# A change to a kernel

A Trainium2 kernel in Tile for eight cores. Each change is traced through the code before it is run; then its result is given, and at the end why.

## The inputs

From the reference program:

~~~python
kernel_name = 'mk_prb_d1_jaxref_r2_1632b0'
~~~

The reference program's inputs, by name, type and shape, before any split over the cores:

~~~text
L0_attn_x: bfloat16 [8, 1024, 512]
L0_attn_wq: bfloat16 [512, 16, 32]
L0_attn_wk: bfloat16 [512, 16, 32]
L0_attn_wv: bfloat16 [512, 16, 32]
L0_attn_wo: bfloat16 [512, 512]
L0_attn_omega: bfloat16 [128, 32]
L0_attn_ln1_g: bfloat16 [512]
L0_attn_ln1_b: bfloat16 [512]
L0_attn_w1: bfloat16 [512, 2048]
L0_attn_b1: bfloat16 [2048]
L0_attn_w2: bfloat16 [2048, 512]
L0_attn_b2: bfloat16 [512]
L0_attn_ln2_g: bfloat16 [512]
L0_attn_ln2_b: bfloat16 [512]
L0_ffn_W_r: bfloat16 [512, 512]
L0_ffn_W_k: bfloat16 [512, 512]
L0_ffn_W_v: bfloat16 [512, 512]
L0_ffn_mu_r: bfloat16 [512]
L0_ffn_mu_k: bfloat16 [512]
~~~

## The kernel

This version passes the check below.

~~~python
import contextlib
import math
import numpy as np
import ml_dtypes
from concourse import bass, mybir
from concourse.libnrt import PhysicalAddress, get_dma_mask_from_physical, logical_to_physical_core_id
BF = mybir.dt.bfloat16
F32 = mybir.dt.float32
ACT = mybir.ActivationFunctionType
ALU = mybir.AluOpType
AX = mybir.AxisListType
S, D, H, K, M, FF = 1024, 512, 16, 32, 128, 2048
NT = S // 128
NC4 = D // 128
KA = K + 1
NARM = 256
def input_shard_spec():
    return {"L0_attn_x": (("core_a", "core_b", "hbm"), None, None)}
def _consts():
    p = np.arange(128)
    ident = np.eye(128)
    sel = np.zeros((128, 4, 128))
    for c in range(4):
        sel[(p % 16) == 4 * c + p // 32, c, :] = 1.0
    return np.concatenate([ident, sel.reshape(128, 512)], axis=1).astype(ml_dtypes.bfloat16)
def kernel(tc, ins, outs):
    nc = tc.nc
    out = outs[0]
    ins = {k: v[tuple(slice(None) for _ in v.shape)] for k, v in ins.items()}
    x = ins["L0_attn_x"]
    cst_d = nc.inline_tensor(_consts(), name="cst_tbl")
    sc = float(K) ** -0.25
    epsq = 1e-6 * math.sqrt(M)
    with (
        tc.tile_pool(name="w", bufs=1) as wp,
        tc.tile_pool(name="a", bufs=1) as ap_,
        tc.tile_pool(name="t", bufs=3) as tp,
        tc.tile_pool(name="sm", bufs=4) as sp,
        tc.tile_pool(name="ps", bufs=1, space=bass.MemoryType.PSUM) as ps,
        contextlib.ExitStack() as exitstack,
    ):
        NB = {"pj": 2, "tr": 1, "pk": 1}
        def bank(name, tag, shape=(128, 512), dt=F32):
            return ps.tile(list(shape), dt, name=name, tag=tag, bufs=NB[tag])
        cur = {}
        def ka(name, shape=(128, 512), dt=F32):
            return cur["pool"].tile(list(shape), dt, name=name, tag="ka", bufs=4)
        def phase(name):
            return tc.tile_pool(name=name, bufs=1, space=bass.MemoryType.PSUM)
        x_sb = ap_.tile([128, NT, D], BF, name="x_sb")
        xr_ = x[0].rearrange("(i p) d -> p i d", p=128)
        cst = wp.tile([128, 640], BF, name="cst")
        jnk = wp.tile([128, 1], F32, name="jnk")
        nc.gpsimd.memset(jnk[:], 1.0)
        mh = wp.tile([128, NT], F32, name="mh")
        nc.gpsimd.memset(mh[:], -0.5)
        nc.gpsimd.tensor_tensor(jnk[:], jnk[:], mh[:, 0:1], ALU.pow)
        wqkv = wp.tile([128, 3, 4, D], BF, name="wqkv", tag="wA")
        wk, wv, wq = wqkv[:, 0], wqkv[:, 1], wqkv[:, 2]
        om_l = wp.tile([128, 4, K], BF, name="om_l")
        vec = wp.tile([32, 128], BF, name="vec")
        f2 = lambda a: a.rearrange("d h k -> d (h k)")
        wap = lambda a: a.rearrange("(a p) n -> p a n", p=128)
        nc.sync.dma_start(out=x_sb[:, 0:1], in_=xr_[:, 0:1])
        nc.scalar.dma_start(out=x_sb[:, 1:2], in_=xr_[:, 1:2])
        nc.sync.dma_start(out=x_sb[:, 2:4], in_=xr_[:, 2:4])
        nc.scalar.dma_start(out=cst[:], in_=cst_d[:, :])
        nc.sync.dma_start(out=x_sb[:, 4:6], in_=xr_[:, 4:6])
        nc.sync.dma_start(out=x_sb[:, 6:8], in_=xr_[:, 6:8])
        nc.scalar.dma_start(out=om_l[:], in_=ins["L0_attn_omega"].unsqueeze(1).to_broadcast([128, 4, K]))
        nc.sync.dma_start(out=wk, in_=wap(f2(ins["L0_attn_wk"])))
        nc.sync.dma_start(out=wv, in_=wap(f2(ins["L0_attn_wv"])))
        nc.sync.dma_start(out=wq, in_=wap(f2(ins["L0_attn_wq"])))
        o = 0
        vec2 = wp.tile([4, 128], BF, name="vec2")
        for nm in ("L0_ffn_mu_r", "L0_ffn_mu_k", "L0_attn_ln1_g", "L0_attn_ln1_b", "L0_attn_b2", "L0_attn_b1"):
            a = ins[nm]
            n = min(a.shape[0] // 128, 12)
            nc.sync.dma_start(out=vec[o:o + n, :], in_=a.rearrange("(a p) -> a p", p=128)[0:n])
            o += n
        nc.sync.dma_start(out=vec2[:], in_=ins["L0_attn_b1"].rearrange("(a p) -> a p", p=128)[12:16])
        r4 = lambda name: tp.tile([128, 4, 512], BF, name=name, tag="r4", bufs=4)
        wk_r, wr_r, wv_r = r4("wk_r"), r4("wr_r"), r4("wv_r")
        for t_, nm in ((wk_r, "W_k"), (wr_r, "W_r"), (wv_r, "W_v")):
            nc.sync.dma_start(out=t_[:], in_=wap(ins["L0_ffn_" + nm]))
        wo = wp.tile([128, 4, D], BF, name="wo")
        nc.sync.dma_start(out=wo[:], in_=wap(ins["L0_attn_wo"]))
        w1 = wp.tile([128, 4, FF], BF, name="w1")
        nc.sync.dma_start(out=w1[:], in_=wap(ins["L0_attn_w1"]))
        g2b = wp.tile([128, D], BF, name="g2b")
        lb2b = wp.tile([128, D], BF, name="lb2b")
        nc.sync.dma_start(out=g2b[:], in_=ins["L0_attn_ln2_g"].partition_broadcast(128))
        nc.sync.dma_start(out=lb2b[:], in_=ins["L0_attn_ln2_b"].partition_broadcast(128))
        ident = cst[:, 0:128]
        sel = cst[:, 128:640].rearrange("p (c m) -> p c m", c=4)
        def rstd_of(mv, n, eps):
            ve = sp.tile([128, n], F32, name="ve", tag=f"ve{n}")
            nc.vector.tensor_scalar(ve[:], mv[:, :, 1], eps, None, ALU.add)
            rs = sp.tile([128, n], F32, name="rs", tag=f"rs{n}")
            nc.gpsimd.tensor_tensor(rs[:], ve[:], mh[:, 0:n], ALU.pow)
            return rs
        xn = ap_.tile([128, NT, D], BF, name="xn")
        xnZ = ap_.tile([128, NC4, S + 2], BF, name="xnZ")
        xnT, xpT = xnZ[:, :, 2:S + 2], xnZ[:, :, 1:S + 1]
        omB = wp.tile([128, 4, 128], BF, name="omB")
        omT = wp.tile([128, 128], BF, name="omT")
        bones = wp.tile([128, 4], BF, name="bones")
        epsw = wp.tile([128, 128], BF, name="epsw")
        vA = ap_.tile([128, NT, H, KA], BF, name="vA", tag="vA")
        nc.gpsimd.memset(omB[:], 0.0)
        nc.gpsimd.memset(bones[:], 0.0)
        nc.gpsimd.memset(epsw[:], epsq)
        nc.gpsimd.memset(xnZ[:, :, 0:2], 0.0)
        for j in range(4):
            nc.gpsimd.memset(bones[32 * j:32 * j + 32, j:j + 1], 1.0)
        nc.gpsimd.memset(vA[:, :, :, K:KA], 1.0)
        omB_ = omB[:].rearrange("p a m -> p (a m)")
        ln = {}
        def ln0_stats(i):
            mv = sp.tile([128, 1, 2], F32, name="mv", tag="mv1")
            st = sp.tile([128, 6], F32, name="st", tag="st")
            nc.vector.bn_stats(st[:], x_sb[:, i])
            nc.vector.bn_aggr(mv[:, 0], st[:])
            ln[i] = mv, rstd_of(mv, 1, 1e-5)
        def ln0_norm(i):
            mv, rs = ln[i]
            nc.vector.tensor_scalar(xn[:, i], x_sb[:, i], mv[:, 0, 0:1], rs[:, 0:1], ALU.subtract, ALU.mult)
            tr = ka("xnt", (128, 4, 128), BF)
            for c in range(4):
                nc.tensor.transpose(tr[:, c], xn[:, i, 128 * c:128 * c + 128], ident)
            nc.scalar.copy(xnT[:, :, 128 * i:128 * i + 128], tr[:])
        def constants():
            tr = bank("omt", "tr", (128, 128), BF)
            nc.tensor.transpose(tr[:], om_l[:].rearrange("p a k -> p (a k)"), ident)
            nc.vector.tensor_copy(omT[:], tr[:])
            for j in range(4):
                nc.vector.tensor_copy(omB[32 * j:32 * j + 32, j, :], omT[32 * j:32 * j + 32, :])
        qT = ap_.tile([128, 4, S], BF, name="qT")
        qsq = ap_.tile([128, NT, 4, 4], F32, name="qsq")
        kS, kT, nsq = {}, {}, {}
        qS = {}
        def proj(w, c, hf, dst, sqd, eng):
            p = bank("proj", "pj")
            t = slice(512 * hf, 512 * hf + 512)
            for kk in range(4):
                nc.tensor.matmul(p[:], w[:, kk, 128 * c:128 * c + 128], xnT[:, kk, t], start=kk == 0, stop=kk == 3)
            if eng is nc.scalar:
                nc.scalar.activation(dst[:, t], p[:], ACT.Copy, scale=sc)
            else:
                nc.vector.tensor_scalar(dst[:, t], p[:], sc, None, ALU.mult)
            nc.gpsimd.tensor_tensor(sqd[:, t], dst[:, t], dst[:, t], ALU.mult)
        def square_sums(src, hf, dst):
            sq = bank("sq", "tr", (128, 4, 4))
            for i in range(4):
                t = 512 * hf + 128 * i
                nc.tensor.matmul(sq[:, i], src[:, t:t + 128], bones[:], start=True, stop=True)
            nc.vector.tensor_scalar(dst, sq[:], -0.5, None, ALU.mult)
        def k_proj(c, hf):
            if hf == 0:
                kT[c] = tp.tile([128, S], BF, name="kT", tag="kT", bufs=2)
                kS[c] = tp.tile([128, S], BF, name="kS", tag="kS", bufs=2)
                nsq[c] = sp.tile([128, NT, 4], F32, name="nsq", tag="nsq")
            proj(wk, c, hf, kT[c], kS[c], nc.scalar)
            square_sums(kS[c], hf, nsq[c][:, 4 * hf:4 * hf + 4])
        def q_proj(c, hf):
            qS = tp.tile([128, S], BF, name="qS", tag="qS", bufs=1)
            proj(wq, c, hf, qT[:, c], qS, nc.vector)
            square_sums(qS, hf, qsq[:, 4 * hf:4 * hf + 4, c])
        def v_proj(i):
            p = bank("vp", "pj")
            for kk in range(4):
                nc.tensor.matmul(p[:], xnT[:, kk, 128 * i:128 * i + 128], wv[:, kk], start=kk == 0, stop=kk == 3)
            if i % 2:
                nc.vector.tensor_copy(vA[:, i, :, 0:K], p[:].rearrange("p (h k) -> p h k", k=K))
            else:
                nc.scalar.copy(vA[:, i, :, 0:K], p[:].rearrange("p (h k) -> p h k", k=K))
            if i == 0:
                nc.gpsimd.tensor_copy(vs[:], vA[:, 0])
            else:
                nc.gpsimd.tensor_tensor(vs[:], vs[:], vA[:, i], ALU.add)
        kv = ap_.tile([128, H, KA], BF, name="kv")
        vs = ap_.tile([128, H, KA], BF, name="vs")
        acc = {}
        def k_step(c, i):
            if i == 0:
                acc[c] = bank("acc", "pk", (128, 4, KA))
            p = ka("k1")[:]
            nc.tensor.matmul(p, kT[c][:, 128 * i:128 * i + 128], omB_, start=True, stop=True)
            nb = sp.tile([128, 4], F32, name="nb", tag="nb")
            nc.vector.reduce_max(nb[:], p.rearrange("p (a m) -> p a m", a=4), axis=AX.X, negate=True)
            nc.vector.tensor_tensor(nb[:], nb[:], nsq[c][:, i], ALU.add)
            e = tp.tile([128, 4, M], BF, name="e", tag="e")
            for j in range(4):
                nc.scalar.activation(e[:, j], p[:, 128 * j:128 * j + 128], ACT.Exp, bias=nb[:, j:j + 1])
            for j in range(4):
                nc.tensor.matmul(acc[c][:, j], e[:, j], vA[:, i, 4 * c + j], start=i == 0 and j == 0, stop=False,
                                 skip_group_check=True)
            if i == NT - 1:
                nc.tensor.matmul(acc[c][:], epsw[:], vs[:, 4 * c:4 * c + 4], start=False, stop=True,
                                 skip_group_check=True)
                nc.vector.tensor_copy(kv[:, 4 * c:4 * c + 4], acc[c][:])
        mxq = ap_.tile([128, NT, 4, 4], F32, name="mxq")
        def q_max(c, i):
            p = ka("q1")[:] if i < 4 else bank("q1", "pj")[:]
            nc.tensor.matmul(p, qT[:, c, 128 * i:128 * i + 128], omB_, start=True, stop=True)
            nc.vector.reduce_max(mxq[:, i, c], p.rearrange("p (a m) -> p a m", a=4), axis=AX.X, negate=True)
        def q_bias(hf):
            i0 = 4 * hf
            nb = sp.tile([128, 4, 16], F32, name="nb16", tag="nb16", bufs=2)
            nc.vector.tensor_tensor(nb[:], qsq[:, i0:i0 + 4].rearrange("p t a b -> p t (a b)"),
                                    mxq[:, i0:i0 + 4].rearrange("p t a b -> p t (a b)"), ALU.add)
            hl = sp.tile([128, 4, 4, 2, 16], BF, name="hl", tag="hl", bufs=2)
            nbb = nb[:].unsqueeze(2).to_broadcast([128, 4, 4, 16])
            nc.vector.tensor_copy(hl[:, :, :, 0], nbb)
            nc.vector.tensor_tensor(hl[:, :, :, 1], nbb, hl[:, :, :, 0], ALU.subtract)
            tr = bank("bTt", "tr", (128, 4, 128), BF)
            for i in range(4):
                nc.tensor.transpose(tr[:, i], hl[:, i].rearrange("p a b c -> p (a b c)"), ident)
            bT = tp.tile([128, 512], BF, name="bT", tag="bT", bufs=2)
            nc.vector.tensor_copy(bT[:], tr[:].rearrange("p a b -> p (a b)"))
            return bT
        def q_exp(hf, eT, bT, c):
            t0 = 512 * hf
            KA4 = cur["pool"].tile([128, 4, 512], F32, name="q2", tag="q2", bufs=1)
            for j in range(4):
                r = slice(32 * j, 32 * j + 32)
                nc.tensor.matmul(KA4[:, j], omT[r, :], qT[r, c, t0:t0 + 512], start=True, stop=False)
            for j in range(4):
                r = slice(32 * j, 32 * j + 32)
                nc.tensor.matmul(KA4[:, j], sel[r, c], bT[r, :], start=False, stop=True)
            nc.scalar.activation(eT[:, 4 * c:4 * c + 4], KA4[:], ACT.Exp)
        def e_tile():
            return tp.tile([128, H, 512], BF, name="eT", tag="big", bufs=2)
        vecT = wp.tile([128, 36], F32, name="vecT")
        muR, muK, g1, b1c, b2c, bff = (vecT[:, 0:4], vecT[:, 4:8], vecT[:, 8:12], vecT[:, 12:16], vecT[:, 16:20],
                                       vecT[:, 20:36])
        def vectors():
            tr = bank("vct", "tr", (128, 36), BF)
            nc.tensor.transpose(tr[:, 0:32], vec[:], ident[0:32, 0:32])
            nc.tensor.transpose(tr[:, 32:36], vec2[:], ident[0:4, 0:4])
            nc.vector.tensor_copy(vecT[:], tr[:])
        aTs, xhs, x1Ts, x1bs = {}, {}, {}, {}
        def at1(ti, eT):
            sl = slice(128 * (ti % 4), 128 * (ti % 4) + 128)
            att = tp.tile([128, H, K], BF, name="att", tag="att", bufs=2)
            for g in range(2):
                nm = ka("nm", (128, 8, KA))
                nc.tensor.matmul(nm[:], epsw[:], kv[:, 8 * g:8 * g + 8], start=True, stop=False,
                                 skip_group_check=True)
                for h in range(8):
                    nc.tensor.matmul(nm[:, h], eT[:, 8 * g + h, sl], kv[:, 8 * g + h], start=False, stop=h == 7,
                                     skip_group_check=True)
                rd = sp.tile([128, 8], F32, name="rd", tag="rd")
                nc.vector.reciprocal(rd[:], nm[:, :, K])
                nc.vector.tensor_tensor(att[:, 8 * g:8 * g + 8], nm[:, :, 0:K],
                                        rd[:].unsqueeze(2).to_broadcast([128, 8, K]), ALU.mult)
            tr = bank("att_t", "tr", (128, 4, 128), BF)
            for c in range(4):
                nc.tensor.transpose(tr[:, c], att[:, 4 * c:4 * c + 4].rearrange("p a b -> p (a b)"), ident)
            aT = tp.tile([128, 4, 128], BF, name="aT", tag="aT", bufs=2)
            nc.vector.tensor_copy(aT[:], tr[:])
            aTs[ti] = aT
        def at2(ti):
            aT = aTs[ti]
            y = bank("wo", "pk")
            nc.tensor.matmul(y[:], ident, xn[:, ti], start=True, stop=False)
            for c in range(4):
                nc.tensor.matmul(y[:], aT[:, c], wo[:, c], start=False, stop=c == 3)
            st = sp.tile([128, 6], F32, name="st", tag="st")
            mv = sp.tile([128, 1, 2], F32, name="mv1", tag="mv1")
            nc.vector.bn_stats(st[:], y[:])
            nc.vector.bn_aggr(mv[:, 0], st[:])
            rs = rstd_of(mv, 1, 1e-6)
            xh = tp.tile([128, D], BF, name="xh", tag="xh", bufs=2)
            nmr = sp.tile([128, 1], F32, name="nmr", tag="nmr")
            nc.vector.scalar_tensor_tensor(nmr[:], mv[:, 0, 0:1], -1.0, rs[:], ALU.mult, ALU.mult)
            nc.scalar.activation(xh[:], y[:], ACT.Identity, bias=nmr[:], scale=rs[:])
            xhs[ti] = xh
        def at3(ti):
            hf = ti // 4
            if ti % 4 == 0:
                x1Ts[hf], x1bs[hf] = r4("x1T"), r4("x1b")
            sl = slice(128 * (ti % 4), 128 * (ti % 4) + 128)
            tr = bank("xh_t", "tr", (128, 4, 128), BF)
            for c in range(4):
                nc.tensor.transpose(tr[:, c], xhs[ti][:, 128 * c:128 * c + 128], ident)
            x1T, x1b = x1Ts[hf], x1bs[hf]
            for c in range(4):
                nc.vector.tensor_scalar(x1T[:, c, sl], tr[:, c], g1[:, c:c + 1], b1c[:, c:c + 1], ALU.mult, ALU.add)
            if ti % 4 == 3:
                for c in range(4):
                    nc.gpsimd.tensor_scalar(x1b[:, c], x1T[:, c], b2c[:, c:c + 1], 0.0, ALU.add, ALU.add)
        gTs = {}
        def f1(hf, f):
            if f == 0:
                gTs[hf] = tp.tile([128, 16, 512], BF, name="gT", tag="big", bufs=2)
            x1T, gT = x1Ts[hf], gTs[hf]
            p = bank("w1", "pj")[:] if hf == 0 else ka("w1")[:]
            for kk in range(4):
                nc.tensor.matmul(p, w1[:, kk, 128 * f:128 * f + 128], x1T[:, kk], start=kk == 0, stop=kk == 3)
            nc.scalar.activation(gT[:, f], p, ACT.Gelu, bias=bff[:, f:f + 1])
        def f2nd(ti, send):
            hf = ti // 4
            gT, x1b = gTs[hf], x1bs[hf]
            sl = slice(128 * (ti % 4), 128 * (ti % 4) + 128)
            y = bank("w2", "pj")
            nc.tensor.matmul(y[:], gT[:, 0, sl], w2[:, 0], start=True, stop=False, skip_group_check=True)
            for c in range(4):
                nc.tensor.matmul(y[:, 128 * c:128 * c + 128], x1b[:, c, sl], ident, start=False, stop=False,
                                 skip_group_check=True)
            for f in range(1, 16):
                nc.tensor.matmul(y[:], gT[:, f, sl], w2[:, f], start=False, stop=f == 15, skip_group_check=True)
            st = sp.tile([128, 6], F32, name="st", tag="st")
            mv = sp.tile([128, 1, 2], F32, name="mv1", tag="mv1")
            nc.vector.bn_stats(st[:], y[:])
            nc.vector.bn_aggr(mv[:, 0], st[:])
            rs = rstd_of(mv, 1, 1e-6)
            z = tp.tile([128, D], BF, name="z", tag="z", bufs=2)
            nc.vector.tensor_scalar(z[:], y[:], mv[:, 0, 0:1], rs[:], ALU.subtract, ALU.mult)
            nc.vector.tensor_tensor(z[:], z[:], g2b[:], ALU.mult)
            send(ti, z)
        F = x_sb
        xrT = ap_.tile([128, 4, S], BF, name="xrT")
        xkT = ap_.tile([128, 4, S], BF, name="xkT")
        WkT = wp.tile([128, 4, D], BF, name="WkT")
        WrT = wp.tile([128, 4, D], BF, name="WrT")
        WvT = wp.tile([128, 4, D], BF, name="WvT")
        kacts = {}
        def w_tr(t, w, hb):
            tr = bank("wT", "pj", (128, 2, 4, 128), BF)
            for c in range(2):
                for dch in range(4):
                    cc = 2 * hb + c
                    nc.tensor.transpose(tr[:, c, dch], w[:, dch, 128 * cc:128 * cc + 128], ident)
            src = tr[:].rearrange("p c d m -> p c (d m)")
            nc.vector.tensor_copy(t[:, 2 * hb:2 * hb + 2], src)
        def mix(c):
            dT = tp.tile([128, S], BF, name="dT", tag="dT", bufs=1)
            nc.gpsimd.tensor_tensor(dT[:], xnT[:, c], xpT[:, c], ALU.subtract)
            nc.vector.scalar_tensor_tensor(xkT[:, c], dT[:], muK[:, c:c + 1], xpT[:, c], ALU.mult, ALU.add)
            nc.vector.scalar_tensor_tensor(xrT[:, c], dT[:], muR[:, c:c + 1], xpT[:, c], ALU.mult, ALU.add)
        def rw_k(hf, dch):
            if not kacts:
                both = ap_.tile([128, 2, 4, 512], BF, name="kact", tag="vA")
                kacts[0], kacts[1] = both[:, 0], both[:, 1]
            p = bank("rk", "pj")
            t0 = 512 * hf
            for kk in range(4):
                nc.tensor.matmul(p[:], WkT[:, kk, 128 * dch:128 * dch + 128], xkT[:, kk, t0:t0 + 512],
                                 start=kk == 0, stop=kk == 3)
            rl = tp.tile([128, 512], BF, name="rl", tag="rl", bufs=2)
            nc.scalar.activation(rl[:], p[:], ACT.Relu, scale=math.sqrt(0.5))
            nc.vector.tensor_tensor(kacts[hf][:, dch], rl[:], rl[:], ALU.mult)
        def rw_o(ti):
            kact = kacts[ti // 4]
            sl = slice(128 * (ti % 4), 128 * (ti % 4) + 128)
            p = bank("rr", "pj")
            for kk in range(4):
                nc.tensor.matmul(p[:], xrT[:, kk, 128 * ti:128 * ti + 128], WrT[:, kk], start=kk == 0, stop=kk == 3)
            th = tp.tile([128, D], BF, name="th", tag="th", bufs=2)
            nc.scalar.activation(th[:], p[:], ACT.Tanh, scale=0.5)
            p = bank("rv", "pj")
            for kk in range(4):
                nc.tensor.matmul(p[:], kact[:, kk, sl], WvT[:, kk], start=kk == 0, stop=kk == 3)
            fo = tp.tile([128, D], BF, name="fo", tag="fo", bufs=2)
            nc.vector.scalar_tensor_tensor(fo[:], th[:], 1.0, p[:], ALU.add, ALU.mult)
            nc.gpsimd.tensor_tensor(fo[:], fo[:], x_sb[:, ti], ALU.add)
            nc.gpsimd.tensor_tensor(F[:, ti], fo[:], lb2b[:], ALU.add)
        land = nc.dram_tensor("land", [8, S, D], BF)
        fin = ap_.tile([128, 4, D], BF, name="fin")
        ENG = mybir.EngineType
        with phase("ph_k") as cur["pool"]:
            with tc.manual_schedule(engines={ENG.PE, ENG.Activation, ENG.DVE, ENG.Pool}):
                for i in range(NT + 1):
                    if i < NT:
                        ln0_stats(i)
                    if i > 0:
                        ln0_norm(i - 1)
                    if i == 5:
                        constants()
                        k_proj(0, 0)
                k_proj(0, 1)
            for i in range(NT):
                v_proj(i)
                k_step(0, i)
                if i in (3, 5):
                    k_proj(1, i // 2 - 1)
            qs = []
            for c in range(4):
                qs += [(q_proj, c, 0)] + [(q_max, c, i) for i in range(4)]
            done = 0
            for c in range(1, 4):
                for i in range(NT):
                    k_step(c, i)
                    if c < 3 and i in (2, 4):
                        k_proj(c + 1, i // 2 - 1)
                    n = len(qs) * (8 * (c - 1) + i + 1) // 24
                    while done < n:
                        f, a, b = qs[done]
                        f(a, b)
                        done += 1
        vectors()
        eT0, eT1 = e_tile(), e_tile()
        with phase("ph_q") as cur["pool"]:
            bT0 = q_bias(0)
            for c in range(4):
                q_exp(0, eT0, bT0, c)
                q_proj(c, 1)
                for i in range(4, 8):
                    q_max(c, i)
                mix(c)
            w2 = wp.tile([128, 16, D], BF, name="w2", tag="wA")
            nc.sync.dma_start(out=w2[:], in_=wap(ins["L0_attn_w2"]))
            bT1 = q_bias(1)
            for t_, w_ in ((WkT, wk_r), (WrT, wr_r), (WvT, wv_r)):
                w_tr(t_, w_, 0)
                w_tr(t_, w_, 1)
            for c in range(4):
                q_exp(1, eT1, bT1, c)
                rw_k(0, c)
        cur["pool"] = exitstack.enter_context(phase("ph_a"))
        for i in range(4):
            at1(i, eT0)
            if i >= 1:
                at2(i - 1)
            if i >= 2:
                at3(i - 2)
            rw_k(1, i)
        at2(3)
        at3(2)
        rw_o(0)
        rw_o(1)
        at3(3)
        rw_o(2)
        rw_o(3)
        for i in range(4, 8):
            at1(i, eT1)
            for f in range(4 * i - 16, 4 * i - 12):
                f1(0, f)
            if i >= 5:
                at2(i - 1)
            if i >= 6:
                at3(i - 2)
        at2(7)
        at3(6)
        at3(7)
        for i in range(4, 8):
            rw_o(i)
        with tc.collective(replica_groups=[list(range(8))], shared_outs=[land[:, :, :]], sems=6) as cc:
            PIECE = {1: (0, 2), 3: (2, 2), 4: (4, 1), 5: (5, 1), 6: (6, 1), 7: (7, 1)}
            order = sorted(PIECE)
            def send(ti, z):
                f_ = fin[:, ti % 4]
                nc.vector.tensor_tensor(f_, z[:], F[:, ti], ALU.add)
                if ti not in PIECE:
                    return
                g = order.index(ti)
                u0, un = PIECE[ti]
                f = fin[:, u0 % 4:u0 % 4 + un]
                rows = slice(128 * u0, 128 * (u0 + un))
                nc.sync.dma_start(out=out[0, rows, :].rearrange("(u p) d -> p u d", p=128), in_=f)
                for arm in tc.SwitchCoreId([mybir.EngineType.Pool, mybir.EngineType.SP], n=NARM):
                    rank = arm.logical % 8
                    if rank == 0:
                        cc.wait_entry_barrier(synchronizes=[])
                        cc.wait_inc(cc.sems[g], 80, acquire=[land[:, rows, :]])
                        nc.sync.dma_start(out=out[1:8, rows, :].rearrange("r s d -> r (s d)"),
                                          in_=land[1:8, rows, :].rearrange("r s d -> r (s d)"))
                        continue
                    dst = logical_to_physical_core_id(arm.logical % 128 - rank, arm.node_id_4, trn_type="TRN2")
                    pa = PhysicalAddress.from_phys(dst)
                    cc.remote_dma(land[rank, rows, :].rearrange("(u p) d -> p u d", p=128), f,
                                  remote_sem=cc.sems[g], pid=pa.pnc, routing_id=pa.rid,
                                  dma_engine_mask=get_dma_mask_from_physical(arm.pa.phys, dst))
            for hf in range(2):
                for f in range(16):
                    f1(hf, f)
                for i in range(4):
                    f2nd(4 * hf + i, send)
~~~

## The check

Each version is built for the chip and then run in the instruction-level simulator with its race detector on. The run must end, and the outputs must be finite and agree with the reference within bounds. A version can fail by a data race, a semaphore race, a deadlock, NaN or inf, wrong values, a read of memory that it has not written, or a refusal by the build. The simulator fills memory that was never written with NaN and refuses most reads of bytes that still belong to an earlier tile. Tile gives a tile its slot at its first write; tiles of one tag take their slots in the order in which the code first writes them, while other ready work may be reordered; a deadlock over slots is found when the kernel is built.

## Change 1, to the kernel above

~~~diff
--- before.py
+++ after.py
@@ -43,8 +43,8 @@
         def bank(name, tag, shape=(128, 512), dt=F32):
             return ps.tile(list(shape), dt, name=name, tag=tag, bufs=NB[tag])
         cur = {}
-        def ka(name, shape=(128, 512), dt=F32):
-            return cur["pool"].tile(list(shape), dt, name=name, tag="ka", bufs=4)
+        def ka(name, shape=(128, 512), dt=F32, tag="ka", n=4):
+            return cur["pool"].tile(list(shape), dt, name=name, tag=tag, bufs=n)
         def phase(name):
             return tc.tile_pool(name=name, bufs=1, space=bass.MemoryType.PSUM)
         x_sb = ap_.tile([128, NT, D], BF, name="x_sb")
@@ -68,8 +68,8 @@
         nc.sync.dma_start(out=x_sb[:, 4:6], in_=xr_[:, 4:6])
         nc.sync.dma_start(out=x_sb[:, 6:8], in_=xr_[:, 6:8])
         nc.scalar.dma_start(out=om_l[:], in_=ins["L0_attn_omega"].unsqueeze(1).to_broadcast([128, 4, K]))
+        nc.sync.dma_start(out=wv, in_=wap(f2(ins["L0_attn_wv"])))
         nc.sync.dma_start(out=wk, in_=wap(f2(ins["L0_attn_wk"])))
-        nc.sync.dma_start(out=wv, in_=wap(f2(ins["L0_attn_wv"])))
         nc.sync.dma_start(out=wq, in_=wap(f2(ins["L0_attn_wq"])))
         o = 0
         vec2 = wp.tile([4, 128], BF, name="vec2")
@@ -125,7 +125,7 @@
         def ln0_norm(i):
             mv, rs = ln[i]
             nc.vector.tensor_scalar(xn[:, i], x_sb[:, i], mv[:, 0, 0:1], rs[:, 0:1], ALU.subtract, ALU.mult)
-            tr = ka("xnt", (128, 4, 128), BF)
+            tr = ka("xnt", (128, 4, 128), BF, "k1", 3)
             for c in range(4):
                 nc.tensor.transpose(tr[:, c], xn[:, i, 128 * c:128 * c + 128], ident)
             nc.scalar.copy(xnT[:, :, 128 * i:128 * i + 128], tr[:])
@@ -139,7 +139,7 @@
         qsq = ap_.tile([128, NT, 4, 4], F32, name="qsq")
         kS, kT, nsq = {}, {}, {}
         qS = {}
-        def proj(w, c, hf, dst, sqd, eng):
+        def proj(w, c, hf, dst, sqd, eng, sq_eng):
             p = bank("proj", "pj")
             t = slice(512 * hf, 512 * hf + 512)
             for kk in range(4):
@@ -148,7 +148,10 @@
                 nc.scalar.activation(dst[:, t], p[:], ACT.Copy, scale=sc)
             else:
                 nc.vector.tensor_scalar(dst[:, t], p[:], sc, None, ALU.mult)
-            nc.gpsimd.tensor_tensor(sqd[:, t], dst[:, t], dst[:, t], ALU.mult)
+            if sq_eng is nc.scalar:
+                nc.scalar.activation(sqd[:, t], p[:], ACT.Square, scale=sc)
+            else:
+                nc.gpsimd.tensor_tensor(sqd[:, t], dst[:, t], dst[:, t], ALU.mult)
         def square_sums(src, hf, dst):
             sq = bank("sq", "tr", (128, 4, 4))
             for i in range(4):
@@ -160,20 +163,20 @@
                 kT[c] = tp.tile([128, S], BF, name="kT", tag="kT", bufs=2)
                 kS[c] = tp.tile([128, S], BF, name="kS", tag="kS", bufs=2)
                 nsq[c] = sp.tile([128, NT, 4], F32, name="nsq", tag="nsq")
-            proj(wk, c, hf, kT[c], kS[c], nc.scalar)
+            proj(wk, c, hf, kT[c], kS[c], nc.scalar, nc.scalar if c == 0 else nc.gpsimd)
+        def k_sq(c, hf):
             square_sums(kS[c], hf, nsq[c][:, 4 * hf:4 * hf + 4])
         def q_proj(c, hf):
-            qS = tp.tile([128, S], BF, name="qS", tag="qS", bufs=1)
-            proj(wq, c, hf, qT[:, c], qS, nc.vector)
-            square_sums(qS, hf, qsq[:, 4 * hf:4 * hf + 4, c])
+            if hf == 0:
+                qS[c] = tp.tile([128, S], BF, name="qS", tag="qS", bufs=2)
+            proj(wq, c, hf, qT[:, c], qS[c], nc.vector, nc.gpsimd)
+        def q_sq(c, hf):
+            square_sums(qS[c], hf, qsq[:, 4 * hf:4 * hf + 4, c])
         def v_proj(i):
             p = bank("vp", "pj")
             for kk in range(4):
                 nc.tensor.matmul(p[:], xnT[:, kk, 128 * i:128 * i + 128], wv[:, kk], start=kk == 0, stop=kk == 3)
-            if i % 2:
-                nc.vector.tensor_copy(vA[:, i, :, 0:K], p[:].rearrange("p (h k) -> p h k", k=K))
-            else:
-                nc.scalar.copy(vA[:, i, :, 0:K], p[:].rearrange("p (h k) -> p h k", k=K))
+            nc.scalar.copy(vA[:, i, :, 0:K], p[:].rearrange("p (h k) -> p h k", k=K))
             if i == 0:
                 nc.gpsimd.tensor_copy(vs[:], vA[:, 0])
             else:
@@ -181,17 +184,24 @@
         kv = ap_.tile([128, H, KA], BF, name="kv")
         vs = ap_.tile([128, H, KA], BF, name="vs")
         acc = {}
-        def k_step(c, i):
-            if i == 0:
-                acc[c] = bank("acc", "pk", (128, 4, KA))
-            p = ka("k1")[:]
-            nc.tensor.matmul(p, kT[c][:, 128 * i:128 * i + 128], omB_, start=True, stop=True)
+        live = {}
+        def k_a(c, i):
+            p = ka("k1", tag="k1", n=3)
+            nc.tensor.matmul(p[:], kT[c][:, 128 * i:128 * i + 128], omB_, start=True, stop=True)
             nb = sp.tile([128, 4], F32, name="nb", tag="nb")
-            nc.vector.reduce_max(nb[:], p.rearrange("p (a m) -> p a m", a=4), axis=AX.X, negate=True)
+            nc.vector.reduce_max(nb[:], p[:].rearrange("p (a m) -> p a m", a=4), axis=AX.X, negate=True)
             nc.vector.tensor_tensor(nb[:], nb[:], nsq[c][:, i], ALU.add)
+            live[c, i] = p, nb
+        def k_b(c, i):
+            p, nb = live[c, i]
             e = tp.tile([128, 4, M], BF, name="e", tag="e")
             for j in range(4):
                 nc.scalar.activation(e[:, j], p[:, 128 * j:128 * j + 128], ACT.Exp, bias=nb[:, j:j + 1])
+            live[c, i] = e
+        def k_c(c, i):
+            e = live.pop((c, i))
+            if i == 0:
+                acc[c] = bank("acc", "pk", (128, 4, KA))
             for j in range(4):
                 nc.tensor.matmul(acc[c][:, j], e[:, j], vA[:, i, 4 * c + j], start=i == 0 and j == 0, stop=False,
                                  skip_group_check=True)
@@ -201,7 +211,7 @@
                 nc.vector.tensor_copy(kv[:, 4 * c:4 * c + 4], acc[c][:])
         mxq = ap_.tile([128, NT, 4, 4], F32, name="mxq")
         def q_max(c, i):
-            p = ka("q1")[:] if i < 4 else bank("q1", "pj")[:]
+            p = ka("q1", tag="q1", n=1)[:] if i < 4 else bank("q1", "pj")[:]
             nc.tensor.matmul(p, qT[:, c, 128 * i:128 * i + 128], omB_, start=True, stop=True)
             nc.vector.reduce_max(mxq[:, i, c], p.rearrange("p (a m) -> p a m", a=4), axis=AX.X, negate=True)
         def q_bias(hf):
@@ -333,12 +343,16 @@
                     cc = 2 * hb + c
                     nc.tensor.transpose(tr[:, c, dch], w[:, dch, 128 * cc:128 * cc + 128], ident)
             src = tr[:].rearrange("p c d m -> p c (d m)")
-            nc.vector.tensor_copy(t[:, 2 * hb:2 * hb + 2], src)
+            nc.scalar.copy(t[:, 2 * hb:2 * hb + 2], src)
         def mix(c):
             dT = tp.tile([128, S], BF, name="dT", tag="dT", bufs=1)
             nc.gpsimd.tensor_tensor(dT[:], xnT[:, c], xpT[:, c], ALU.subtract)
             nc.vector.scalar_tensor_tensor(xkT[:, c], dT[:], muK[:, c:c + 1], xpT[:, c], ALU.mult, ALU.add)
-            nc.vector.scalar_tensor_tensor(xrT[:, c], dT[:], muR[:, c:c + 1], xpT[:, c], ALU.mult, ALU.add)
+            if c < 2:
+                nc.vector.scalar_tensor_tensor(xrT[:, c], dT[:], muR[:, c:c + 1], xpT[:, c], ALU.mult, ALU.add)
+            else:
+                nc.gpsimd.tensor_tensor(xrT[:, c], dT[:], muR[:, c:c + 1].to_broadcast([128, S]), ALU.mult)
+                nc.gpsimd.tensor_tensor(xrT[:, c], xrT[:, c], xpT[:, c], ALU.add)
         def rw_k(hf, dch):
             if not kacts:
                 both = ap_.tile([128, 2, 4, 512], BF, name="kact", tag="vA")
@@ -369,55 +383,77 @@
         land = nc.dram_tensor("land", [8, S, D], BF)
         fin = ap_.tile([128, 4, D], BF, name="fin")
         ENG = mybir.EngineType
-        with phase("ph_k") as cur["pool"]:
-            with tc.manual_schedule(engines={ENG.PE, ENG.Activation, ENG.DVE, ENG.Pool}):
-                for i in range(NT + 1):
-                    if i < NT:
-                        ln0_stats(i)
-                    if i > 0:
-                        ln0_norm(i - 1)
-                    if i == 5:
-                        constants()
-                        k_proj(0, 0)
-                k_proj(0, 1)
-            for i in range(NT):
-                v_proj(i)
-                k_step(0, i)
-                if i in (3, 5):
-                    k_proj(1, i // 2 - 1)
+        with phase("ph_k") as cur["pool"], tc.manual_schedule(
+                engines={ENG.PE, ENG.Activation, ENG.DVE, ENG.Pool}):
+            for i in range(NT + 2):
+                if i < NT:
+                    ln0_stats(i)
+                if 0 < i <= NT:
+                    ln0_norm(i - 1)
+                if i > 1:
+                    v_proj(i - 2)
+                if i == 4:
+                    constants()
+                if i == 6:
+                    k_proj(0, 0)
+                if i == 7:
+                    k_sq(0, 0)
+            k_proj(0, 1)
+            fill = {}
+            for c in range(3):
+                fill[c, 1] = [(k_proj, c + 1, 0)]
+                fill[c, 3] = [(k_proj, c + 1, 1)]
+                fill[c, 5] = [(k_sq, c + 1, 0)]
+                fill[c, 6] = [(k_sq, c + 1, 1)]
+            fill[0, 7] = []
+            fill[0, 1].insert(0, (k_sq, 0, 1))
+            fill[0, 6].append((q_proj, 0, 0))
+            fill[0, 7].append((q_proj, 0, 1))
             qs = []
             for c in range(4):
-                qs += [(q_proj, c, 0)] + [(q_max, c, i) for i in range(4)]
+                qs += [(q_max, c, 0), (q_max, c, 1), (q_sq, c, 0), (q_max, c, 2)]
+                if c < 3:
+                    qs += [(q_proj, c + 1, 0), (q_proj, c + 1, 1)]
+                qs += [(q_sq, c, 1), (q_max, c, 3)]
+            steps = [(c, i) for c in range(4) for i in range(NT)]
             done = 0
-            for c in range(1, 4):
-                for i in range(NT):
-                    k_step(c, i)
-                    if c < 3 and i in (2, 4):
-                        k_proj(c + 1, i // 2 - 1)
-                    n = len(qs) * (8 * (c - 1) + i + 1) // 24
-                    while done < n:
-                        f, a, b = qs[done]
-                        f(a, b)
-                        done += 1
+            k_a(*steps[0])
+            k_a(*steps[1])
+            for s_, (c, i) in enumerate(steps):
+                if s_ + 2 < len(steps):
+                    k_a(*steps[s_ + 2])
+                for f, a, b in fill.get((c, i), ()):
+                    f(a, b)
+                n = len(qs) * max(0, s_ - 7) // 24
+                while done < n:
+                    f, a, b = qs[done]
+                    f(a, b)
+                    done += 1
+                k_b(c, i)
+                if s_ > 0:
+                    k_c(*steps[s_ - 1])
+            k_c(3, 7)
         vectors()
         eT0, eT1 = e_tile(), e_tile()
         with phase("ph_q") as cur["pool"]:
             bT0 = q_bias(0)
+            w_tr(WkT, wk_r, 0)
             for c in range(4):
                 q_exp(0, eT0, bT0, c)
-                q_proj(c, 1)
+                mix(c)
                 for i in range(4, 8):
                     q_max(c, i)
-                mix(c)
+            w_tr(WkT, wk_r, 1)
             w2 = wp.tile([128, 16, D], BF, name="w2", tag="wA")
             nc.sync.dma_start(out=w2[:], in_=wap(ins["L0_attn_w2"]))
             bT1 = q_bias(1)
-            for t_, w_ in ((WkT, wk_r), (WrT, wr_r), (WvT, wv_r)):
-                w_tr(t_, w_, 0)
-                w_tr(t_, w_, 1)
             for c in range(4):
                 q_exp(1, eT1, bT1, c)
                 rw_k(0, c)
+                if c < 2:
+                    w_tr(WrT, wr_r, c)
+                else:
+                    w_tr(WvT, wv_r, c - 2)
         cur["pool"] = exitstack.enter_context(phase("ph_a"))
         for i in range(4):
             at1(i, eT0)
~~~

### Trace

1. The diff, in order.
 - `ka` gains `tag` and `n`; its defaults stay `"ka"` and 4.
 - The `wv` DMA moves ahead of `wk`; both fill parts of `wqkv`.
 - `xnt` moves to PSUM tag `k1` with 3 slots.
 - `proj` gains `sq_eng`: for k with c == 0 the square runs on ScalarE from PSUM, otherwise on Pool.
 - `k_sq` and `q_sq` are split off. `qS` becomes a dict with two slots of [128, 1024] bf16.
 - `v_proj` always evacuates on ScalarE.
 - `k_step` becomes `k_a`, `k_b`, `k_c`; `live` carries `p`, `nb`, then `e`.
 - `q_max` takes tag `q1`, one slot, for i < 4.
 - `w_tr` copies on ScalarE. `mix` uses two Pool instructions for `xrT` when c ≥ 2.
 - The `ph_k` body is wholly under `manual_schedule` with `fill`, `qs` and `steps`. In `ph_q`, `q_proj` is gone, and `w_tr` and `mix` move.

2. PSUM banks. `ps` holds pj 2 + tr 1 + pk 1 = 4. `ph_k` holds k1 3 + q1 1 = 4, so the total is 8. Does anything in `ph_k` still ask for the default `ka` tag? Its remaining users are `nm` in `at1` and `w1` in `f1`, both called after `ph_a` opens. `ph_q` holds `q2`, 4 × 2 KiB = 4 banks. The sum is exactly full and fits.

3. SBUF, since `qS` grows by 2,048 bytes. The `a` pool: five 8,192 tiles, xnZ 8,208, vA 8,448, fin 4,096, and qsq, mxq, kv, vs 3,136 give 64,848. The `w` pool: wA 16,384, w1 16,384, three transposed weights 12,288, wo 4,096 and small tiles give about 55,040. The `t` pool: r4 16,384, big 32,768, kT and kS 8,192, qS 4,096, e 3,072, nine remaining two-slot or 2,048-byte groups 18,432, giving 82,944. The `sm` pool is about 3,968. The total is 206,800 bytes against roughly 208 KiB = 212,992, which the Trainium skill gives as usable per partition. About 6 KiB remain.

4. The prologue, i = 0..9. i = 0: stats(0). i = 1: stats(1), norm(0). i = 2: stats(2), norm(1), `v_proj(0)`, whose `xnT` block came from norm(0). i = 4: norm(3), `v_proj(2)`, `constants`. i = 6: `k_proj(0, 0)` reads columns 0..511, written by norms 0..3. i = 7: `k_sq(0, 0)` reads `kS[0]`. i = 8: norm(7). i = 9: `v_proj(7)`. Then `k_proj(0, 1)` reads blocks 4..7, all written. Two `mv1`/`rs1` tiles are live against four slots. `vs` is created before the calls, and `if i == 0: nc.gpsimd.tensor_copy(vs[:], vA[:, 0])` starts it.

5. Could the three `k1` slots jam under fixed order? Before the loop `k_a` writes steps 0 and 1. At s = 0 it writes step 2, so 0, 1, 2 are live; `k_b(0)` is the last reader of tile 0. At s = 1 step 3 takes tile 0's slot, whose readers precede it in the code. At s = 16 the live ones are 16, 17, 18. At s = 30 and 31 no new tile is asked for. At most three `nb` tiles are live against four. `e` of step s is written while step s − 1 awaits `k_c`: two against three. The closing call `k_c(3, 7)` drains the last one.

6. Does `k_a` read `nsq` before `k_sq` writes it? For c = 0, `k_a(0, 4)` runs at s = 2, and `fill[0, 1].insert(0, (k_sq, 0, 1))` runs at s = 1. `k_a(0, 0..3)` use half 0, ready in the prologue. For c + 1, `k_a(c+1, 0)` runs at step (c, 6), before that step's fill; half 0 was summed in fill (c, 5). `k_a(c+1, 4)` runs at (c+1, 2), while half 1 was summed at (c, 6). The projections at (c, 1) and (c, 3) precede all of these.

7. Two-slot tags. `kT[2]` is first written at (1, 1); `kT[0]` was last read by `k_a(0, 7)` at (0, 5). `kS[2]` needs `kS[0]`, last read at (0, 1). `acc[c+1]` first gets a write in `k_c(c+1, 0)`, after `k_c(c, 7)` copied `acc[c]` to `kv`. Its `start` is set once, on i == 0 and j == 0, and `pk` is this bank's only tag, so no other start clears the group's bits.

8. The q list has 8 + 8 + 8 + 6 = 30 entries. At s = 7, n = 0, and `q_proj(0, 1)` comes from fill. At s = 8, n = 30·1//24 = 1: `q_max(0, 0)`, with `qT` ready. At s = 19, n = 15; at s = 31, n = 30, so all run. `qS[1]` starts while `qS[0]` is live; `qS[2]` comes in the c = 1 entries, after `(q_sq, 0, 1)`. Two slots suffice. `q1` is read by its reduce in the same call, and so are `tr` and `pj` tiles.

9. Removed from `ph_q`: `q_proj(c, 1)`. Who writes `qT` and `qsq` for half 1? The entries `(q_proj, c+1, 1)`, `(q_sq, c, 1)` and fill (0, 7), for every c. `mxq` blocks 4..7 still come from `q_max` before `q_bias(1)`. `wq` is last read in `ph_k`, so `w2` taking tag `wA` follows every reader.

10. A cyclic wait across engines in the manual block? Each data or slot wait found above points to an instruction earlier in the code, and the four fixed queues follow that code. DMAs inside the block: none. No cycle can close.

11. Operand legality. `nc.scalar.activation(sqd[:, t], p[:], ACT.Square, scale=sc)` gives (sc·p)², PSUM to SBUF, legal on ScalarE; it squares the unrounded value, a bf16-size change in half a norm. The Pool instructions in `mix` read `dT`, `vecT`, `xrT`, `xnZ`, all SBUF. `muR[:, c:c + 1].to_broadcast([128, S])` is fp32 with step 0 beside bf16, and GpSimd's ordinary elementwise path computes in fp32. dT·muR + xpT matches the fused form, with one more bf16 rounding. `vecT` is filled by `vectors()` before `ph_q`.

12. `w_tr`: a [128, 2, 4, 128] bf16 tile is 2 KiB, one bank; the copy shapes are both [128, 2, 512]. Both `WkT` halves precede `rw_k(0, 0)`. `WrT` is filled at c = 0, 1 and `WvT` at c = 2, 3, before `rw_o`. `wk_r`, `wr_r`, `wv_r` are thus last read before `x1b` and the later r4 tiles need their slots. `kact` takes `vA`'s slot after `k_c(3, 7)`.

13. Weighing: no fault was found. The riskiest access is the third `k1` slot reused by `k_a(s + 2)`, closed by `k_b` of step s − 1 standing one iteration earlier. The residual doubt is the Pool mixed-dtype broadcast and the tight SBUF. The forecast is that the version passes.

Verdict before the run: it passes the check (chance of passing: 87 in 100).

### Result

The version passed the check.

## Why change 1 passed

A near version read memory that it had not written, or went out of bounds:

~~~text
concourse.bass_interp.WorkerFailure: Worker process crashed during simulation: 1 (exit code 1), 2 (exit code 1), 3 (exit code 1), 4 (exit code 1), 5 (exit code 1), 6 (exit code 1), 7 (exit code 1), 8 (exit code 1)
Worker 1 raised RuntimeError: Attempt to read data for sbuf tensor nsq_438 (id: 84) accessed memory that's uninitialized
(The other workers' errors are in this exception's `raised`, and on stderr.)
~~~

From that version to this one:

~~~diff
--- before.py
+++ after.py
@@ -402,9 +402,10 @@
             fill = {}
             for c in range(3):
-                fill[c, 2] = [(k_proj, c + 1, 0)]
-                fill[c, 4] = [(k_proj, c + 1, 1)]
-                fill[c, 6] = [(k_sq, c + 1, 0)]
-                fill[c, 7] = [(k_sq, c + 1, 1)]
-            fill.setdefault((0, 1), []).append((k_sq, 0, 1))
+                fill[c, 1] = [(k_proj, c + 1, 0)]
+                fill[c, 3] = [(k_proj, c + 1, 1)]
+                fill[c, 5] = [(k_sq, c + 1, 0)]
+                fill[c, 6] = [(k_sq, c + 1, 1)]
+            fill[0, 7] = []
+            fill[0, 1].insert(0, (k_sq, 0, 1))
             fill[0, 6].append((q_proj, 0, 0))
             fill[0, 7].append((q_proj, 0, 1))
~~~

The tightest order is between the sums in `nsq` and the `k_a` that adds them. The loop calls `k_a(*steps[s_ + 2])` before it runs `fill.get((c, i), ())`, so at (c, 6) it emits `k_a(c+1, 0)`, whose `nc.vector.tensor_tensor(nb[:], nb[:], nsq[c][:, i], ALU.add)` reads half 0. The only writer of that half is `k_sq(c+1, 0)`.

In this version `fill[c, 5] = [(k_sq, c + 1, 0)]` emits the writer one trip earlier. The near version had `fill[c, 6] = [(k_sq, c + 1, 0)]`. There, the `nsq` tile was made by `k_proj(c+1, 0)` at (c, 2), but the read at (c, 6) stood before the write at (c, 6). That matches "accessed memory that's uninitialized" on `nsq_438`. The first case is likely `nsq[1]`, at s = 6; the message does not give the step.

Half 1 has more room: its first reader is `k_a(c+1, 4)` at (c+1, 2), and the near version's (c, 7) was already early enough. The deciding rule comes from the code and the message: a tile like `nsq`, filled by the core's own instructions and read by VectorE, must be written by an instruction that stands before its reader, because such a write that stands later in the code cannot supply that read.

The trace in hindsight. The forecast was right. Step 6 decided it: it placed `k_a(c+1, 0)` "at step (c, 6), before that step's fill" and the sum for half 0 at (c, 5), which is the exact margin the near version lacked. Step 13 named the `k1` slot reuse as the riskiest access, while the near run shows `nsq` had a margin of one trip.



The pass settles both doubts of step 13 for build and simulation: the broadcast `muR` operand on Pool was accepted, and the SBUF total fitted. Behaviour on a chip was not run.

To carry over. When a software-pipelined loop issues its lookahead stage before its filler work, place each filler that writes the lookahead's operands in an earlier trip than the first read, and check this separately for each half.
